# A change to a kernel

A Trainium2 kernel in Tile for eight cores. Each change is traced through the code before it is run; then its result is given, and at the end why.

## The inputs

From the reference program:

~~~python
kernel_name = 'mk_vit_tower_cls_d1_tok_img512_r4_650008'
~~~

The reference program's inputs, by name, type and shape, before any split over the cores:

~~~text
x: bfloat16 [64, 3, 224, 224]
cls_tok: bfloat16 [1, 1, 128]
L0_tok_W_main: bfloat16 [64, 768]
L0_tok_b_main: bfloat16 [64]
L0_tok_W_sx: bfloat16 [16, 768]
L0_tok_b_sx: bfloat16 [16]
L0_tok_W_sy: bfloat16 [16, 768]
L0_tok_b_sy: bfloat16 [16]
L0_tok_ln_g: bfloat16 [128]
L0_tok_ln_b: bfloat16 [128]
L0_attn_w_qkv: bfloat16 [384, 128]
L0_attn_w_proj: bfloat16 [128, 128]
L0_attn_b_proj: bfloat16 [128]
L0_ffn_router_w: bfloat16 [64, 128]
L0_ffn_bias: bfloat16 [64]
L0_ffn_shared_w_gate: bfloat16 [2, 64, 128]
L0_ffn_shared_w_up: bfloat16 [2, 64, 128]
L0_ffn_shared_w_down: bfloat16 [2, 128, 64]
L0_ffn_w_gate: bfloat16 [64, 64, 128]
L0_ffn_w_up: bfloat16 [64, 64, 128]
L0_ffn_w_down: bfloat16 [64, 128, 64]
~~~

## The kernel

This version passes the check below.

~~~python
import numpy as np
import ml_dtypes
import concourse.bass as bass
from concourse import mybir
BF = mybir.dt.bfloat16
F16 = mybir.dt.float16
F32 = mybir.dt.float32
AF = mybir.ActivationFunctionType
ALU = mybir.AluOpType
AX = mybir.AxisListType
PSUM = bass.MemoryType.PSUM
T = 394
S = 197
CAP = 2364.0
DELTA = 8.0
GROUP = [list(range(8))]
TS = (0, 98, 197, 295)
RS = (0, 98, 197, 295)
def input_shard_spec():
    return {}
def _consts():
    I = np.eye(128, dtype=np.float32)
    C = I - 1.0 / 128
    M = [C.copy()] + [np.zeros((128, 128), np.float32) for _ in range(4)]
    for o in range(16):
        M[1][80 + o] = C[64 + o]
        M[2][64 + o] = C[80 + o]
        M[3][112 + o] = C[96 + o]
        M[4][96 + o] = C[112 + o]
    sel = np.zeros((128, 128), np.float32)
    for r in range(128):
        sel[r // 2, r] = 1.0
    cn = np.zeros((128, 2), np.float32)
    cn[0:98, 0] = 1.0
    cn[0:99, 1] = 1.0
    R = np.zeros((128, 128), np.float32)
    R[:80, :80] = I[:80, :80]
    R[64:80, 80:96] = np.eye(16)
    R[96:112, 96:112] = np.eye(16)
    R[96:112, 112:128] = np.eye(16)
    M.append(R @ C)
    h = np.concatenate(M + [I, sel, cn], 1).astype(np.float16)
    ones = np.full((128, 128), 1.0 / 128, np.float32)
    b = np.concatenate([I, ones, np.ones((128, 32), np.float32)], 1).astype(ml_dtypes.bfloat16)
    f = np.zeros((128, 4), np.float32)
    f[:, 0] = 1e-5
    f[16::32, 1] = 1.0
    w = np.zeros((8, 8), np.float16)
    for p in range(8):
        w[p, :p] = 1.0
    return h, b, f, w
def kernel(tc, ins, outs):
    nc = tc.nc
    out = outs[0]
    with (
        tc.tile_pool(name="cst", bufs=1) as cst,
        tc.tile_pool(name="img", bufs=2) as img,
        tc.tile_pool(name="wk", bufs=4) as wk,
        tc.tile_pool(name="st", bufs=4) as st,
        tc.tile_pool(name="moe", bufs=3) as mo,
        tc.tile_pool(name="a2p", bufs=8) as a2p,
        tc.tile_pool(name="xp", bufs=3) as xp,
        tc.tile_pool(name="pep", bufs=3) as pep,
        tc.tile_pool(name="pgu", bufs=2, space=PSUM) as pgu,
        tc.tile_pool(name="pfr", bufs=4, space=PSUM) as pfr,
    ):
        _body(tc, nc, ins, out, cst, img, wk, st, mo, a2p, xp, pep, pgu, pfr)
def _body(tc, nc, ins, out, cst, img, wk, st, mo, a2p, xp, pep, pgu, pfr):
    V, A, P, G = nc.vector, nc.scalar, nc.tensor, nc.gpsimd
    pid = nc.sync.partition_id()
    def D(name):
        return ins[name][:]
    ch, cb, cf, cw = _consts()
    h_sb = cst.tile([128, 1026], F16, name="h_sb")
    b_sb = cst.tile([128, 288], BF, name="b_sb")
    f_sb = cst.tile([128, 4], F32, name="f_sb")
    wp_sb = cst.tile([8, 2], F16, name="wp_sb")
    wn = cst.tile([128, 2048], BF, name="wn")
    V.memset(wn[64:128, 0:768], 0.0)
    V.memset(wn[:, 768:1024], 0.0)
    V.memset(wn[:, 1792:2048], 0.0)
    xt = {}
    def load_x(q):
        t = xp.tile([128, 14, 224], BF, name=f"xt{q}", tag="xt")
        for i in range(2):
            for c in range(3):
                src = ins["x"][bass.ds(pid * 2 + (16 * q + i), 1), c, :, :]
                nc.sync.dma_start(
                    out=t[64 * i + 16 * c : 64 * i + 16 * c + 16],
                    in_=src.rearrange("o (ph py) x -> py (o ph) x", py=16),
                )
        xt[q] = t
    load_x(0)
    f2 = "o c y x -> o (c y x)"
    A.dma_start(out=b_sb[:], in_=nc.inline_tensor(cb, name="cb")[:])
    A.dma_start(out=wn[0:64, 0:768], in_=D("L0_tok_W_main").rearrange(f2) if len(ins["L0_tok_W_main"].shape) == 4 else D("L0_tok_W_main"))
    A.dma_start(out=wn[64:80, 0:768], in_=D("L0_tok_W_sx"))
    sy = D("L0_tok_W_sy").rearrange("o (c y) -> o c y", c=3)
    wn3 = wn[:, 0:768].rearrange("o (c y) -> o c y", c=3)
    A.dma_start(out=wn3[96:112, :, 128:256], in_=sy[:, :, 0:128])
    A.dma_start(out=wn3[112:128, :, 0:128], in_=sy[:, :, 128:256])
    G.dma_start(out=h_sb[:], in_=nc.inline_tensor(ch, name="ch")[:])
    G.dma_start(out=f_sb[:], in_=nc.inline_tensor(cf, name="cf")[:])
    A.preload_act_table_set("natural_log_exp_and_others")
    cwd = nc.inline_tensor(cw, name="cw")
    V.memset(wp_sb[:, 1:2], 1.0)
    M = [h_sb[:, 128 * k : 128 * k + 128] for k in range(6)]
    id16, sel = h_sb[:, 768:896], h_sb[0:64, 896:1024]
    idb, onesD, ones32 = b_sb[:, 0:128], b_sb[:, 128:256], b_sb[:, 256:288]
    epsc, onec = f_sb[:, 0:1], f_sb[:, 1:2]
    vec = cst.tile([128, 8], BF, name="vec")
    vecf = cst.tile([128, 8], F32, name="vecf")
    def col(ap):
        return ap.unsqueeze(1)
    V.memset(vec[:], 0.0)
    G.dma_start(out=vec[0:64, 0:1], in_=col(D("L0_tok_b_main")))
    G.dma_start(out=vec[64:80, 0:1], in_=col(D("L0_tok_b_sx")))
    G.dma_start(out=vec[96:112, 0:1], in_=col(D("L0_tok_b_sy")))
    G.dma_start(out=vec[:, 1:2], in_=col(D("L0_tok_ln_g")))
    G.dma_start(out=vec[:, 2:3], in_=col(D("L0_tok_ln_b")))
    G.dma_start(out=vec[:, 3:4], in_=col(D("L0_attn_b_proj")))
    G.dma_start(out=vec[:, 4:5], in_=D("cls_tok").rearrange("a b d -> d (a b)"))
    V.tensor_copy(out=vecf[:], in_=vec[:])
    qkv_n = cst.tile([128, 3, 128], BF, name="qkv_n")
    G.dma_start(out=qkv_n[:], in_=D("L0_attn_w_qkv").rearrange("(t o) d -> o t d", t=3))
    pr_n = cst.tile([128, 128], BF, name="pr_n")
    G.dma_start(out=pr_n[:], in_=D("L0_attn_w_proj"))
    rw_n = cst.tile([64, 128], BF, name="rw_n")
    G.dma_start(out=rw_n[:], in_=D("L0_ffn_router_w"))
    rb = cst.tile([100, 64], BF, name="rb")
    G.dma_start(out=rb[:], in_=D("L0_ffn_bias").partition_broadcast(100))
    load_x(1)
    load_x(2)
    wn3g = cst.tile([128, 2, 4, 128], BF, name="wn3g")
    wn3d = cst.tile([128, 64, 8], BF, name="wn3d")
    for t, n in enumerate(("gate", "up")):
        src = D("L0_ffn_w_" + n).rearrange("e (c h k) d -> c e h k d", c=8, h=2)[bass.ds(pid, 1)]
        for h_ in range(2):
            nc.sync.dma_start(out=wn3g[h_::2, t].rearrange("e k d -> e (k d)"), in_=src[:, :, h_].rearrange("o e k d -> (o e) (k d)"))
    nc.sync.dma_start(out=wn3d[:], in_=D("L0_ffn_w_down").rearrange("e d (c f) -> c d e f", c=8)[bass.ds(pid, 1)].rearrange("o d e f -> (o d) e f"))
    sh_n = cst.tile([128, 3, 128], BF, name="sh_n")
    for t, n in enumerate(("gate", "up")):
        nc.sync.dma_start(out=sh_n[:, t], in_=D("L0_ffn_shared_w_" + n).rearrange("e f d -> (e f) d"))
    nc.sync.dma_start(out=sh_n[:, 2].rearrange("d (e f) -> d e f", e=2), in_=D("L0_ffn_shared_w_down").rearrange("e d f -> d e f"))
    load_x(3)
    nc.sync.dma_start(out=wp_sb[:, 0:1], in_=cwd[bass.ds(pid, 1), :].rearrange("o r -> r o"))
    bc = cst.tile([128, 1], F32, name="bc")
    vec16 = cst.tile([128, 1], F16, name="vec16")
    V.tensor_copy(out=vec16[:], in_=vec[:, 0:1])
    def bank(dt=F32):
        return pfr.tile([128, 512 if dt == F32 else 1024], dt, name="pb", tag="pb")
    def bank2():
        return pgu.tile([128, 2, 512], F32, name="p2", tag="p2")
    wt = cst.tile([128, 16, 128], BF, name="wt")
    V.memset(wt[:], 0.0)
    wtp = [bank(BF), bank(BF)]
    V.tensor_copy(out=wn[:, 1024:1792], in_=wn[:, 0:768])
    wnv = wn[:].rearrange("o (y x) -> o y x", x=16)
    for px in range(16):
        P.transpose(wtp[px // 8][:, 128 * (px % 8) : 128 * (px % 8) + 128], wnv[:, :, px], idb)
    for k in range(2):
        v = wtp[k][:].rearrange("p (x o) -> p x o", o=128)
        V.tensor_copy(out=wt[:, 8 * k : 8 * k + 8, 0:64], in_=v[:, :, 0:64])
        A.copy(out=wt[:, 8 * k : 8 * k + 8, 96:128], in_=v[:, :, 96:128])
        if k == 0:
            A.copy(out=wt[:, 8:16, 64:80], in_=v[:, :, 64:80])
        else:
            A.copy(out=wt[:, 0:8, 80:96], in_=v[:, :, 64:80])
    pb = bank()
    P.matmul(pb[:, 0:1], M[5], vec16[:], start=True, stop=True)
    V.tensor_copy(out=bc[:], in_=pb[:, 0:1])
    wq = cst.tile([128, 128], BF, name="wq")
    wkz = cst.tile([128, 2, 4, 2, 16], BF, name="wkz")
    wv = cst.tile([128, 128], BF, name="wv")
    wpr = cst.tile([128, 128], BF, name="wpr")
    rwT = cst.tile([128, 64], BF, name="rwT")
    rbf = cst.tile([100, 64], F32, name="rbf")
    G.memset(wkz[:], 0.0)
    def attn_weights():
        pb = bank(BF)
        for t in range(3):
            P.transpose(pb[:, 128 * t : 128 * t + 128], qkv_n[:, t, :], idb)
        P.transpose(pb[:, 384:512], pr_n[:], idb)
        P.transpose(pb[:, 512:576], rw_n[:], idb[0:64, 0:64])
        V.tensor_copy(out=wq[:], in_=pb[:, 0:128])
        kv4 = pb[:, 128:256].rearrange("o (j r d) -> o j r d", j=4, r=2)
        for r in range(2):
            V.tensor_copy(out=wkz[:, r, :, r], in_=kv4[:, :, r])
        A.copy(out=wv[:], in_=pb[:, 256:384])
        A.copy(out=wpr[:], in_=pb[:, 384:512])
        V.tensor_copy(out=rwT[:], in_=pb[:, 512:576])
        G.tensor_copy(out=rbf[:], in_=rb[:])
    wmy = cst.tile([128, 12, 128], BF, name="wmy")
    wall = cst.tile([128, 8, 12, 128], BF, name="wall")
    wsh = cst.tile([128, 3, 128], BF, name="wsh")
    def moe_weights():
        pa, pb = bank(BF), bank(BF)
        for t in range(2):
            for k in range(4):
                P.transpose(pa[:, 128 * (4 * t + k) : 128 * (4 * t + k) + 128], wn3g[:, t, k, :], idb)
        wdf = wn3d[:].rearrange("d e f -> d (e f)")
        for k in range(4):
            P.transpose(pb[:, 128 * k : 128 * k + 128], wdf[:, k::4], idb)
        for k in range(3):
            P.transpose(pb[:, 512 + 128 * k : 640 + 128 * k], sh_n[:, k, :], idb)
        V.tensor_copy(out=wmy[:, 0:8].rearrange("p b c -> p (b c)"), in_=pa[:])
        A.copy(out=wmy[:, 8:12].rearrange("p b c -> p (b c)"), in_=pb[:, 0:512])
        V.tensor_copy(out=wsh[:, 0:2].rearrange("p b c -> p (b c)"), in_=pb[:, 512:768])
        V.tensor_scalar(out=wsh[:, 2], in0=pb[:, 768:896], scalar1=0.5, scalar2=None, op0=ALU.mult)
        wf = wall[:].rearrange("p r b c -> p r (b c)")
        with tc.collective(replica_groups=GROUP, shared_outs=[wf], sems=1) as cc:
            (recv,) = cc.sems
            inc = cc.remote_dma_broadcast_einops(wf, wmy[:].rearrange("p b c -> p (b c)"), remote_sem=recv, repeat="R p f -> S p R f")
            cc.wait_inc(recv, inc, acquire=[wf])
    KP = 456
    qk = [cst.tile([128, 3, KP], F16, name=f"qk_{i}") for i in range(4)]
    v17 = [cst.tile([128, 4, 8, 17], F16, name=f"v17_{i}") for i in range(4)]
    hns = [cst.tile([128, KP], F16, name=f"hn_{i}") for i in range(4)]
    for i in range(4):
        G.memset(qk[i][:, :, T:KP], 0.0)
        G.memset(hns[i][:, T:KP], 0.0)
        G.memset(v17[i][:, :, :, 16:17], 1.0)
    ztot = cst.tile([128, 4, 2, 16], F32, name="ztot")
    zer = cst.tile([64, T], F16, name="zer")
    G.memset(zer[:], 0.0)
    onesr = h_sb[0:100, 1024:1026]
    allc = [cst.tile([8, 64], F16, name=f"allc{q}") for q in range(4)]
    KT = ((0, 128), (128, 69))
    def rstd_of(sq, n):
        pv = bank()
        P.matmul(pv[:, 0:n], onesD, sq, start=True, stop=True)
        ln = img.tile([128, T], F32, name="ln", tag="ln")
        A.activation(out=ln[:, 0:n], in_=pv[:, 0:n], func=AF.Ln, bias=epsc)
        rs = wk.tile([128, T], F16, name="rs", tag="rs")
        A.activation(out=rs[:, 0:n], in_=ln[:, 0:n], func=AF.Exp, scale=-0.5)
        return rs
    def center(src, dt, act=False):
        pc = bank()
        P.matmul(pc[:, 0:T], M[0], src, start=True, stop=True)
        hc = wk.tile([128, T], dt, name="hc", tag="hc" if dt == F16 else "hc32")
        V.tensor_copy(out=hc[:], in_=pc[:, 0:T])
        sq = wk.tile([128, T], BF, name="sq", tag="sq")
        if act:
            A.activation(out=sq[:], in_=pc[:, 0:T], func=AF.Square)
        else:
            G.tensor_tensor(out=sq[:], in0=hc[:], in1=hc[:], op=ALU.mult)
        return hc, sq
    res = {}
    scored = [0]
    def front(q):
        x = xt[q]
        pf = bank2()
        for px in range(16):
            for i in range(2):
                P.matmul(
                    pf[:, i, 0:196].rearrange("p (a b) -> p a b", a=14),
                    wt[64 * i : 64 * i + 48, px, :],
                    x[64 * i : 64 * i + 48, :, px::16],
                    start=px == 0,
                    stop=px == 15,
                    tile_position=(64 * i, 0),
                )
        fs = wk.tile([128, 2, 14, 14], F16, name="fs", tag="fs")
        V.tensor_copy(out=fs[:].rearrange("p i a b -> p i (a b)"), in_=pf[:, :, 0:196])
        yield 3.5
        pt = bank()
        ptv = pt[:, 0:392].rearrange("p (i a b) -> p i a b", i=2, a=14)
        for i in range(2):
            P.matmul(ptv[:, i], M[0], fs[:, i], start=True, stop=False)
            P.matmul(ptv[:, i, :, 0:13], M[1], fs[:, i, :, 1:14], start=False, stop=False)
            P.matmul(ptv[:, i, :, 1:14], M[2], fs[:, i, :, 0:13], start=False, stop=False)
            P.matmul(ptv[:, i, 0:13, :], M[3], fs[:, i, 1:14, :], start=False, stop=False)
            P.matmul(ptv[:, i, 1:14, :], M[4], fs[:, i, 0:13, :], start=False, stop=True)
        t0 = wk.tile([128, 392], F16, name="t0", tag="t0")
        V.tensor_scalar(out=t0[:], in0=pt[:, 0:392], scalar1=bc[:], scalar2=None, op0=ALU.add)
        sq = wk.tile([128, T], BF, name="sq", tag="sq")
        if q < 2:
            A.activation(out=sq[:, 0:392], in_=pt[:, 0:392], func=AF.Square, bias=bc[:])
        else:
            G.tensor_tensor(out=sq[:, 0:392], in0=t0[:], in1=t0[:], op=ALU.mult)
        yield 4.0
        rs = rstd_of(sq[:, 0:392], 392)
        t1 = wk.tile([128, 2, 196], F16, name="t1", tag="t1")
        V.tensor_tensor(out=t1[:].rearrange("p i n -> p (i n)"), in0=t0[:], in1=rs[:, 0:392], op=ALU.mult)
        h = wk.tile([128, 2, S], F16, name="h", tag="h")
        V.tensor_scalar(out=h[:, :, 1:S], in0=t1[:], scalar1=vecf[:, 1:2], scalar2=vecf[:, 2:3], op0=ALU.mult, op1=ALU.add)
        V.tensor_copy(out=h[:, :, 0], in_=vecf[:, 4:5].to_broadcast([128, 2]))
        hf = h[:].rearrange("p i n -> p (i n)")
        yield 2.3
        hn = hns[q]
        hc, sq = center(hf, F16, q < 2)
        yield 2.3
        rs = rstd_of(sq[:], T)
        V.tensor_tensor(out=hn[:, 0:T], in0=hc[:], in1=rs[:], op=ALU.mult)
        yield 2.2
        for t, w in enumerate((wq[:], wkz[:, 0], wkz[:, 1])):
            pa = bank()
            P.matmul(pa[:, 0:T], w if t == 0 else w.rearrange("p j a d -> p (j a d)"), hn[:, 0:T], start=True, stop=True)
            V.tensor_copy(out=qk[q][:, t, 0:T], in_=pa[:, 0:T])
        pb = bank()
        for c in range(4):
            o = S * (c // 2) + 128 * (c % 2)
            P.matmul(pb[:, 128 * c : 128 * c + 128], hn[:, o : o + 128], wv[:], start=True, stop=True)
        V.tensor_copy(out=v17[q][:, :, :, 0:16], in_=pb[:].rearrange("p (c h d) -> p c h d", c=4, d=16))
        yield 2.8
        ot = wk.tile([128, 2, 2, 8, 16], F16, name="ot", tag="ot")
        pes = [None, None]
        def scores(i, kt):
            k0, n = KT[kt]
            if kt == 0:
                pes[i] = pep.tile([128, 2, 8, 198], BF, name="pe", tag="pe")
            pe = pes[i]
            for jj in range(2):
                ps = bank2()
                for r in range(2):
                    for b in range(2):
                        j = 2 * jj + b
                        rw = slice(32 * j, 32 * j + 32)
                        P.matmul(ps[:, b, 198 * r : 198 * r + 198], qk[q][rw, 1 + r, S * i + k0 : S * i + k0 + 128], qk[q][rw, 0, S * i : S * i + 198], start=True, stop=True, tile_position=(32 * j, 0))
                A.activation(out=pe[0:n, kt, 4 * jj : 4 * jj + 4].rearrange("p (b r) s -> p b (r s)", b=2), in_=ps[0:n, :, 0:396], func=AF.Exp, scale=0.25)
        def outer(i):
            pe = pes[i]
            po = bank()
            for h_ in range(8):
                for qt in range(2):
                    o0 = 136 * qt + 17 * h_
                    for kt, (k0, n) in enumerate(KT):
                        P.matmul(po[:, o0 : o0 + 17], pe[0:n, kt, h_, 70 * qt : 70 * qt + 128], v17[q][0:n, 2 * i + kt, h_, :], start=kt == 0, stop=kt == 1)
            pov = po[:, 0:272].rearrange("p (c d) -> p c d", d=17)
            V.tensor_copy(out=ztot[:, q, i], in_=pov[:, :, 16])
            rz = wk.tile([128, 16], F32, name="rz", tag="rz")
            V.reciprocal(out=rz[:], in_=ztot[:, q, i])
            V.tensor_tensor(out=ot[:, i].rearrange("p t h d -> p (t h) d"), in0=pov[:, :, 0:16], in1=rz[:].unsqueeze(2).to_broadcast([128, 16, 16]), op=ALU.mult)
        scores(0, 0)
        yield 1.5
        scores(0, 1)
        yield 1.5
        scores(1, 0)
        yield 0.8
        outer(0)
        yield 0.8
        scores(1, 1)
        scored[0] += 2
        yield 2.0
        outer(1)
        yield 2.0
        pq = bank(F16)
        for i in range(2):
            for qt in (1, 0):
                c = 198 * i + 70 * qt
                P.transpose(pq[:, c : c + 128], ot[:, i, qt].rearrange("p h d -> p (h d)"), id16)
        o16 = wk.tile([128, 2, S], F16, name="o16", tag="o16")
        A.copy(out=o16[:], in_=pq[:, 0:396].rearrange("p (i s) -> p i s", i=2)[:, :, 0:S])
        yield 1.2
        pp = bank()
        P.matmul(pp[:, 0:T], wpr[:], o16[:].rearrange("p i s -> p (i s)"), start=True, stop=True)
        h2 = st.tile([128, T], F16, name="h2", tag="h2")
        V.scalar_tensor_tensor(out=h2[:], in0=pp[:, 0:T], scalar=vecf[:, 3:4], in1=hf, op0=ALU.add, op1=ALU.add)
        yield 1.0
        y = st.tile([128, T + 2], F16, name="y", tag="y")
        G.memset(y[:, T : T + 2], 0.0)
        hc, sq = center(h2[:], F32)
        yield (2.3, "V3")
        rs = rstd_of(sq[:], T)
        V.tensor_tensor(out=y[:, 0:T], in0=hc[:], in1=rs[:], op=ALU.mult)
        res[f"y{q}"] = y
        res[f"h{q}"] = h2
        gB = st.tile([128, T], BF, name="gB", tag="gB")
        res[f"g{q}"] = gB
        yield 2.3
        pr = bank()
        for t in range(4):
            P.matmul(pr[0:100, 64 * t : 64 * t + 64], y[:, RS[t] : RS[t] + 100], rwT[:], start=True, stop=True)
        lg = wk.tile([100, 4, 64], F32, name="lg", tag="lg")
        V.tensor_tensor(out=lg[:], in0=pr[0:100, 0:256].rearrange("p (t e) -> p t e", t=4), in1=rbf[:].unsqueeze(1).to_broadcast([100, 4, 64]), op=ALU.add)
        m8 = wk.tile([100, 4, 8], F32, name="m8", tag="m8")
        for t in range(4):
            V.max(out=m8[:, t], in_=lg[:, t])
        gm = wk.tile([100, 2, 4, 64], F16, name="gm", tag="gm")
        em = wk.tile([100, 4, 64], F32, name="em", tag="em")
        V.tensor_tensor(out=gm[:, 1], in0=lg[:], in1=m8[:, :, 5:6].to_broadcast([100, 4, 64]), op=ALU.is_ge)
        yield 1.5 if q == 0 else 4.0
        pc = bank()
        for t in range(4):
            P.matmul(pc[0:1, 0:64], onesr[:, t % 2 : t % 2 + 1], gm[:, 1, t], start=t == 0, stop=t == 3)
        cnt = wk.tile([1, 64], F16, name="cnt", tag="cnt")
        V.tensor_copy(out=cnt[:], in_=pc[0:1, 0:64])
        with tc.collective(replica_groups=GROUP, shared_outs=[allc[q][:]], sems=1) as cc:
            (recv,) = cc.sems
            inc = cc.remote_dma_broadcast_einops(allc[q][:], cnt[:], remote_sem=recv, repeat="R p f -> S (R p) f")
            cc.wait_inc(recv, inc, acquire=[allc[q][:]])
        yield (2.0, "X")
        G.tensor_tensor(out=em[:], in0=lg[:], in1=m8[:, :, 0:1].to_broadcast([100, 4, 64]), op=ALU.subtract)
        A.activation(out=em[:], in_=em[:], func=AF.Exp)
        den = wk.tile([100, 3, 4], F32, name="den", tag="den")
        V.tensor_reduce(out=den[:, 0], in_=em[:], axis=AX.X, op=ALU.add)
        G.tensor_tensor(out=em[:], in0=em[:], in1=gm[:, 1], op=ALU.mult)
        V.tensor_reduce(out=den[:, 1], in_=em[:], axis=AX.X, op=ALU.add)
        V.scalar_tensor_tensor(out=den[:, 1], in0=den[:, 0], scalar=1e-9, in1=den[:, 1], op0=ALU.mult, op1=ALU.add)
        V.reciprocal(out=den[:, 2], in_=den[:, 1])
        G.tensor_tensor(out=gm[:, 0], in0=em[:], in1=den[:, 2].unsqueeze(2).to_broadcast([100, 4, 64]), op=ALU.mult)
        yield 3.0 if q == 0 else 5.0
        pg = bank(F16)
        pgv = pg[0:64, 0:800].rearrange("p (s i n) -> p s i n", s=2, i=2)
        for s in (1, 0):
            for t in range(4):
                n = 98 + 2 * (t % 2)
                P.transpose(pgv[:, s, t // 2, 98 * (t % 2) : 98 * (t % 2) + n], gm[0:n, s, t, :], id16[0:n, 0:n])
        rk = img.tile([64, T], F32, name="rk", tag="rk")
        V.tensor_tensor_scan(out=rk[:, 0:S], data0=pgv[:, 1, 0, 0:S], data1=zer[:, 0:S], initial=0.0, op0=ALU.add, op1=ALU.add)
        V.tensor_tensor_scan(out=rk[:, S:T], data0=pgv[:, 1, 1, 0:S], data1=zer[:, 0:S], initial=rk[:, S - 1 : S], op0=ALU.add, op1=ALU.add)
        yield 2.0 if q == 0 else 4.0
        po = bank()
        for p in range(q + 1):
            P.matmul(po[0:64, 0:1], allc[p][:], wp_sb[:, 0:1] if p == q else wp_sb[:, 1:2], start=p == 0, stop=p == q)
        lim = wk.tile([64, 1], F32, name="lim", tag="lim")
        V.tensor_scalar(out=lim[:], in0=po[0:64, 0:1], scalar1=-1.0, scalar2=CAP, op0=ALU.mult, op1=ALU.add)
        gk = wk.tile([64, T], F16, name="gk", tag="gk")
        V.scalar_tensor_tensor(out=gk[:].rearrange("p (i n) -> p i n", i=2), in0=rk[:].rearrange("p (i n) -> p i n", i=2), scalar=lim[:], in1=pgv[:, 0, :, 0:S], op0=ALU.is_le, op1=ALU.mult)
        yield 1.0 if q == 0 else 4.0
        pgb = bank()
        P.matmul(pgb[:, 0:T], sel, gk[:], start=True, stop=True)
        V.tensor_copy(out=gB[:], in_=pgb[:, 0:T])
    obuf = cst.tile([99, 4, 4, 128], BF, name="obuf")
    ogat = [cst.tile([128, 8, 512], BF, name=f"ogat{i}") for i in range(2)]
    accs = {}
    def moe_up(q, k):
        y, gB = res[f"y{q}"], res[f"g{q}"]
        ws = [wsh[:, t] for t in range(3)] if k == 0 else [wall[:, (k - 1) // 4, 4 * t + (k - 1) % 4] for t in range(3)]
        if k % 3 < 2:
            p2 = bank2()
            pG, pU = p2[:, 0], p2[:, 1]
        else:
            pG, pU = bank(), bank()
        P.matmul(pG[:, 0:T], ws[0], y[:, 0:T], start=True, stop=True)
        P.matmul(pU[:, 0:T], ws[1], y[:, 0:T], start=True, stop=True)
        s = mo.tile([128, T], BF, name="s", tag="s")
        A.activation(out=s[:], in_=pG[:, 0:T], func=AF.Silu)
        heavy = k % 2 == 1
        if heavy:
            u = mo.tile([128, T], BF, name="u", tag="u")
            A.copy(out=u[:], in_=pU[:, 0:T])
            uin = u[:]
        else:
            uin = pU[:, 0:T]
        a1 = (a2p if k == 0 else mo).tile([128, T], BF, name="a1", tag="a2" if k == 0 else "a1")
        V.tensor_tensor(out=a1[:], in0=s[:], in1=uin, op=ALU.mult)
        a2 = a1
        if k > 0:
            a2 = a2p.tile([128, T], BF, name="a2", tag="a2")
            e = V if heavy else G
            e.tensor_tensor(out=a2[:], in0=a1[:], in1=gB[:], op=ALU.mult)
        return ws[2], a2
    def moe_down(q, k, wd, a2):
        if k == 0:
            accs[q] = bank()
        P.matmul(accs[q][:, 0:T], wd, a2[:], start=k == 0, stop=k == 32)
    def moe_sum(q):
        h2 = res[f"h{q}"]
        acc = accs[q]
        oT = mo.tile([128, T + 2], BF, name="oT", tag="oT")
        G.memset(oT[:, T : T + 2], 0.0)
        V.tensor_tensor(out=oT[:, 0:T], in0=acc[:, 0:T], in1=h2[:], op=ALU.add)
        res[f"o{q}"] = oT
    def moe_out(q):
        oT = res[f"o{q}"]
        po = bank(BF)
        for t in range(4):
            P.transpose(po[0:99, 128 * t : 128 * t + 128], oT[:, t : t + 393 : 4], idb)
        ob = obuf[:, q].rearrange("p t d -> p (t d)")
        A.copy(out=ob, in_=po[0:99, 0:512])
        og = ogat[q % 2][0:99]
        with tc.collective(replica_groups=GROUP, shared_outs=[og], sems=1) as cc:
            (recv,) = cc.sems
            inc = cc.remote_dma_broadcast_einops(og, ob, remote_sem=recv, repeat="R p f -> S p R f")
            cc.wait_inc(recv, inc, acquire=[og])
        of = out[:, :, :].rearrange("b s d -> (b s) d")[q * 3152 : (q + 1) * 3152].rearrange("(r s) d -> s r d", r=8)
        nc.sync.dma_start(out=of[0:392].rearrange("(p t) r d -> p r t d", t=4).rearrange("p r t d -> p r (t d)"), in_=og[0:98])
        nc.sync.dma_start(out=of[392:394].rearrange("t r d -> r t d").rearrange("r t d -> r (t d)").unsqueeze(0), in_=og[98:99, :, 0:256])
    LAG = 5
    OUT_LAG = 5
    step = [0]
    def moe_all():
        pend, outs_due = [], []
        for q in range(4):
            for k in range(33):
                pend.append((q, k) + moe_up(q, k))
                if len(pend) > LAG:
                    e = pend.pop(0)
                    moe_down(*e)
                    if e[1] == 32:
                        moe_sum(e[0])
                        outs_due.append((step[0] + OUT_LAG, e[0]))
                if outs_due and outs_due[0][0] <= step[0]:
                    moe_out(outs_due.pop(0)[1])
                step[0] += 1
                yield 0.62
        for e in pend:
            moe_down(*e)
        moe_sum(3)
        moe_out(3)
    fr = [front(q) for q in range(4)]
    nxt = [None] * 4
    vt = [DELTA * q for q in range(4)]
    SLOTS = (12, 26, 40, 54)
    manual = {mybir.EngineType.PE, mybir.EngineType.Activation}
    with tc.manual_schedule(engines=manual):
        live = set(range(4))
        parked = {}
        loaded = prepared = started = False
        switched = [None]
        moe_gen, mvt = moe_all(), None
        moe_live = True
        while live or parked or moe_live:
            if not loaded and (min(vt[i] for i in live) if live else 99) >= 3.0:
                attn_weights()
                loaded = True
            if not prepared and (min(vt[i] for i in live) if live else 99) >= 14.0:
                moe_weights()
                prepared = True
            if not started and scored[0] == 8 and 0 not in live:
                started, mvt = True, min(vt[i] for i in live) if live else 0.0
            for q in list(parked):
                if step[0] >= parked[q]:
                    if switched[0] != parked[q]:
                        switched[0] = parked[q]
                        A.preload_act_table_set("natural_log_exp_and_others")
                    del parked[q]
                    live.add(q)
                    vt[q] = mvt - 0.01 * (4 - q)
            cand = [(vt[i], i) for i in live]
            if started and moe_live:
                cand.append((mvt, 4))
            if not cand:
                break
            v, q = min(cand)
            if q == 4:
                d = next(moe_gen, None)
                if d is None:
                    moe_live = False
                else:
                    mvt += d
                continue
            d = next(fr[q], None)
            if d is None:
                live.discard(q)
                continue
            if isinstance(d, tuple):
                d, nm = d
                if started:
                    live.discard(q)
                    parked[q] = next(x for x in SLOTS if x > step[0] + 3)
            vt[q] += d
~~~

## The check

Each version is built for the chip and then run in the instruction-level simulator with its race detector on. The run must end, and the outputs must be finite and agree with the reference within bounds. A version can fail by a data race, a semaphore race, a deadlock, NaN or inf, wrong values, a read of memory that it has not written, or a refusal by the build. The simulator fills memory that was never written with NaN and refuses most reads of bytes that still belong to an earlier tile. Tile gives a tile its slot at its first write; tiles of one tag take their slots in the order in which the code first writes them, while other ready work may be reordered; a deadlock over slots is found when the kernel is built. The race detector takes semaphore waits and drains, with what follows from them, as order. Queue order serves between TensorE's matmuls and transposes, except in the row-tile case below; on another engine it does not order a compute instruction's write after an earlier compute instruction's read, whatever the distance. It also counts as data races, when nothing orders them, two engines on one PSUM bank and 32-partition quadrant, reads included; two matmuls from different row tiles of one tiling mode into one bank and quadrant; and two Pool instructions in which different Q7 cores both read or both write the same 16 partitions, the cores being counted from each operand's start partition. A wait on an engine's compute instruction covers its earlier compute instructions. Most reads of SBUF or PSUM bytes last written under another tensor's name are refused, padding included.

## Change 1, to the kernel above

~~~diff
--- before.py
+++ after.py
@@ -12,7 +12,7 @@
 T = 394
 S = 197
 CAP = 2364.0
-DELTA = 8.0
+DELTA = 6.0
 GROUP = [list(range(8))]
 TS = (0, 98, 197, 295)
 RS = (0, 98, 197, 295)
@@ -54,6 +54,7 @@
     out = outs[0]
     with (
         tc.tile_pool(name="cst", bufs=1) as cst,
+        tc.tile_pool(name="cst1", bufs=1) as cst1,
         tc.tile_pool(name="img", bufs=2) as img,
         tc.tile_pool(name="wk", bufs=4) as wk,
         tc.tile_pool(name="st", bufs=4) as st,
@@ -64,8 +65,8 @@
         tc.tile_pool(name="pgu", bufs=2, space=PSUM) as pgu,
         tc.tile_pool(name="pfr", bufs=4, space=PSUM) as pfr,
     ):
-        _body(tc, nc, ins, out, cst, img, wk, st, mo, a2p, xp, pep, pgu, pfr)
-def _body(tc, nc, ins, out, cst, img, wk, st, mo, a2p, xp, pep, pgu, pfr):
+        _body(tc, nc, ins, out, cst, cst1, img, wk, st, mo, a2p, xp, pep, pgu, pfr)
+def _body(tc, nc, ins, out, cst, cst1, img, wk, st, mo, a2p, xp, pep, pgu, pfr):
     V, A, P, G = nc.vector, nc.scalar, nc.tensor, nc.gpsimd
     pid = nc.sync.partition_id()
     def D(name):
@@ -222,6 +223,8 @@
         G.memset(v17[i][:, :, :, 16:17], 1.0)
     ztot = cst.tile([128, 4, 2, 16], F32, name="ztot")
     zer = cst.tile([64, T], F16, name="zer")
+    nhalf = cst.tile([100, 4], F32, name="nhalf")
+    G.memset(nhalf[:], -0.5)
     G.memset(zer[:], 0.0)
     onesr = h_sb[0:100, 1024:1026]
     allc = [cst.tile([8, 64], F16, name=f"allc{q}") for q in range(4)]
@@ -237,20 +240,25 @@
     def center(src, dt, act=False):
         pc = bank()
         P.matmul(pc[:, 0:T], M[0], src, start=True, stop=True)
-        hc = wk.tile([128, T], dt, name="hc", tag="hc" if dt == F16 else "hc32")
+        hc = (wk if dt == F16 else img).tile([128, T], dt, name="hc", tag="hc" if dt == F16 else "hc32")
         V.tensor_copy(out=hc[:], in_=pc[:, 0:T])
-        sq = wk.tile([128, T], BF, name="sq", tag="sq")
+        sq = wk.tile([128, T + 2], BF, name="sq", tag="sq")
+        if dt == F32:
+            G.memset(sq[:, T : T + 2], 0.0)
         if act:
-            A.activation(out=sq[:], in_=pc[:, 0:T], func=AF.Square)
-        else:
-            G.tensor_tensor(out=sq[:], in0=hc[:], in1=hc[:], op=ALU.mult)
+            A.activation(out=sq[:, 0:T], in_=pc[:, 0:T], func=AF.Square)
+        else:
+            G.tensor_tensor(out=sq[:, 0:T], in0=hc[:], in1=hc[:], op=ALU.mult)
         return hc, sq
     res = {}
+    begun = []
     scored = [0]
     def front(q):
         x = xt[q]
         pf = bank2()
         for px in range(16):
+            if px == 8:
+                yield 1.6
             for i in range(2):
                 P.matmul(
                     pf[:, i, 0:196].rearrange("p (a b) -> p a b", a=14),
@@ -262,7 +270,7 @@
                 )
         fs = wk.tile([128, 2, 14, 14], F16, name="fs", tag="fs")
         V.tensor_copy(out=fs[:].rearrange("p i a b -> p i (a b)"), in_=pf[:, :, 0:196])
-        yield 3.5
+        yield 1.9
         pt = bank()
         ptv = pt[:, 0:392].rearrange("p (i a b) -> p i a b", i=2, a=14)
         for i in range(2):
@@ -273,7 +281,7 @@
             P.matmul(ptv[:, i, 1:14, :], M[4], fs[:, i, 0:13, :], start=False, stop=True)
         t0 = wk.tile([128, 392], F16, name="t0", tag="t0")
         V.tensor_scalar(out=t0[:], in0=pt[:, 0:392], scalar1=bc[:], scalar2=None, op0=ALU.add)
-        sq = wk.tile([128, T], BF, name="sq", tag="sq")
+        sq = wk.tile([128, T + 2], BF, name="sq", tag="sq")
         if q < 2:
             A.activation(out=sq[:, 0:392], in_=pt[:, 0:392], func=AF.Square, bias=bc[:])
         else:
@@ -290,7 +298,7 @@
         hn = hns[q]
         hc, sq = center(hf, F16, q < 2)
         yield 2.3
-        rs = rstd_of(sq[:], T)
+        rs = rstd_of(sq[:, 0:T], T)
         V.tensor_tensor(out=hn[:, 0:T], in0=hc[:], in1=rs[:], op=ALU.mult)
         yield 2.2
         for t, w in enumerate((wq[:], wkz[:, 0], wkz[:, 1])):
@@ -360,9 +368,25 @@
         y = st.tile([128, T + 2], F16, name="y", tag="y")
         G.memset(y[:, T : T + 2], 0.0)
         hc, sq = center(h2[:], F32)
-        yield (2.3, "V3")
-        rs = rstd_of(sq[:], T)
-        V.tensor_tensor(out=y[:, 0:T], in0=hc[:], in1=rs[:], op=ALU.mult)
+        yield 2.3
+        if not begun:
+            rs = rstd_of(sq[:, 0:T], T)
+            V.tensor_tensor(out=y[:, 0:T], in0=hc[:], in1=rs[:], op=ALU.mult)
+        else:
+            pv = bank()
+            for t in range(4):
+                P.matmul(pv[0:100, t : t + 1], sq[:, RS[t] : RS[t] + 100], onesD[:, 0:1], start=True, stop=True)
+            va = wk.tile([100, 2, 4], F32, name="va", tag="va")
+            V.tensor_scalar(out=va[:, 0], in0=pv[0:100, 0:4], scalar1=1e-5, scalar2=None, op0=ALU.add)
+            G.tensor_tensor(out=va[:, 1], in0=va[:, 0], in1=nhalf[:], op=ALU.pow)
+            rb_ = cst1.tile([100, 4, 128], F16, name="rb_", tag="rb_")
+            A.copy(out=rb_[:], in_=va[:, 1].unsqueeze(2).to_broadcast([100, 4, 128]))
+            yield 5.0
+            ps = bank()
+            for t in range(4):
+                n = 98 + t % 2
+                P.matmul(ps[:, RS[t] : RS[t] + n], rb_[0:n, t, :], id16[0:n, 0:n], start=True, stop=True)
+            V.tensor_tensor(out=y[:, 0:T], in0=hc[:], in1=ps[:, 0:T], op=ALU.mult)
         res[f"y{q}"] = y
         res[f"h{q}"] = h2
         gB = st.tile([128, T], BF, name="gB", tag="gB")
@@ -389,9 +413,17 @@
             (recv,) = cc.sems
             inc = cc.remote_dma_broadcast_einops(allc[q][:], cnt[:], remote_sem=recv, repeat="R p f -> S (R p) f")
             cc.wait_inc(recv, inc, acquire=[allc[q][:]])
-        yield (2.0, "X")
+        yield 2.0
         G.tensor_tensor(out=em[:], in0=lg[:], in1=m8[:, :, 0:1].to_broadcast([100, 4, 64]), op=ALU.subtract)
-        A.activation(out=em[:], in_=em[:], func=AF.Exp)
+        if not begun:
+            A.activation(out=em[:], in_=em[:], func=AF.Exp)
+        else:
+            th = cst1.tile([100, 4, 64], F32, name="th", tag="th")
+            A.activation(out=th[:], in_=em[:], func=AF.Tanh, scale=0.5)
+            G.tensor_scalar(out=em[:], in0=th[:], scalar1=1.0, scalar2=None, op0=ALU.add)
+            V.tensor_scalar(out=th[:], in0=th[:], scalar1=-1.0, scalar2=1.0, op0=ALU.mult, op1=ALU.add)
+            V.reciprocal(out=th[:], in_=th[:])
+            G.tensor_tensor(out=em[:], in0=em[:], in1=th[:], op=ALU.mult)
         den = wk.tile([100, 3, 4], F32, name="den", tag="den")
         V.tensor_reduce(out=den[:, 0], in_=em[:], axis=AX.X, op=ALU.add)
         G.tensor_tensor(out=em[:], in0=em[:], in1=gm[:, 1], op=ALU.mult)
@@ -500,18 +532,14 @@
         moe_sum(3)
         moe_out(3)
     fr = [front(q) for q in range(4)]
-    nxt = [None] * 4
     vt = [DELTA * q for q in range(4)]
-    SLOTS = (12, 26, 40, 54)
     manual = {mybir.EngineType.PE, mybir.EngineType.Activation}
     with tc.manual_schedule(engines=manual):
         live = set(range(4))
-        parked = {}
         loaded = prepared = started = False
-        switched = [None]
         moe_gen, mvt = moe_all(), None
         moe_live = True
-        while live or parked or moe_live:
+        while live or moe_live:
             if not loaded and (min(vt[i] for i in live) if live else 99) >= 3.0:
                 attn_weights()
                 loaded = True
@@ -519,15 +547,8 @@
                 moe_weights()
                 prepared = True
             if not started and scored[0] == 8 and 0 not in live:
+                begun.append(1)
                 started, mvt = True, min(vt[i] for i in live) if live else 0.0
-            for q in list(parked):
-                if step[0] >= parked[q]:
-                    if switched[0] != parked[q]:
-                        switched[0] = parked[q]
-                        A.preload_act_table_set("natural_log_exp_and_others")
-                    del parked[q]
-                    live.add(q)
-                    vt[q] = mvt - 0.01 * (4 - q)
             cand = [(vt[i], i) for i in live]
             if started and moe_live:
                 cand.append((mvt, 4))
@@ -545,9 +566,4 @@
             if d is None:
                 live.discard(q)
                 continue
-            if isinstance(d, tuple):
-                d, nm = d
-                if started:
-                    live.discard(q)
-                    parked[q] = next(x for x in SLOTS if x > step[0] + 3)
-            vt[q] += d
+            vt[q] += d * (1.6 if started else 1.0)
~~~

### Trace

1. Hunks, in order.
- `DELTA` 8.0 → 6.0: start offsets of the four fronts.
- New pool `cst1` (bufs=1), passed into `_body`.
- `nhalf` [100,4] F32, memset to -0.5 by Pool.
- `center`: F32 `hc` moves to `img` (2 slots, tag `hc32`); `sq` becomes [128,396] with its two last columns zeroed in the F32 case.
- `begun` list; a `yield 1.6` at `px == 8` while `pf` (tag `p2`) is open; the later yield becomes 1.9.
- `sq` of the patch stage widened; `rstd_of(sq[:, 0:T], T)`.
- LN2: an alternative path when `begun`: `pv`, `va`, `rb_` (`cst1`), a `yield 5.0`, `ps`.
- Softmax: Tanh path with `th` (`cst1`) when `begun`.
- Scheduler: parking, `SLOTS` and the Exp/Ln preload removed; after the start every front delay is scaled by 1.6.

2. Space. `hc32` goes from 4 to 2 slots of 1576 B, saving 3152 B. Added are `rb_` 1024 B, `th` 1024 B, `va` 4 × 32 B, `nhalf` 16 B and a few bytes in `sq`. Even with padding the total shrinks.

3. Shapes of the LN2 path. `sq[:, RS[t] : RS[t] + 100]` ends at 395 for t=3, inside 396; columns 394 and 395 are written by `G.memset(sq[:, T : T + 2], 0.0)` under the same name. `pv[0:100, t:t+1]` gets the mean of squares per token; rows 0..99 are all written, so `va` is fully defined, the padding row being 1e-5, whose power -0.5 is about 316 and fits F16. `ps[:, RS[t]:RS[t]+n]` with n = 98, 99, 98, 99 covers 0..393. Each matmul there has `start=True` on its own columns; the Trainium skill's PSUM page says this flag clears bits over the bank, not data, so earlier columns survive. Pool reads only SBUF (`va`, `nhalf`). The Trainium skill does not list which engines take `pow`; nothing printed decides it.

4. Does Tanh give the exponential? With t = tanh(x/2), (1+t)/(1-t) = e^x; x ≤ 0, so 1-t lies in [1,2] and the reciprocal is finite. `th` is fully written by ACT before its Pool and Vector uses. The maths holds.

5. Does `pf` held across a yield starve tag `p2`? Front 3 opens `pf` at 18.0 and closes it at 19.6; front 0 runs `scores(0, 1)` at 18.6, which takes two `bank2()` tiles in turn. One slot stays free, and each `ps` is emptied by its own `A.activation` before the next needs it. A strict ring would fail, but `accs[q]` is already held through 33 steps while other `pb` tiles come and go, so slots come from a free set. No cycle. The two `i` halves of `pf` lie in separate banks and their bits persist across the yield.

6. Virtual times before the start. Segment starts relative to a front's offset: patch 0 and 1.6, shifts 3.5, LN1 7.5, centre 9.8, `hn` 12.1, qkv 14.3, scores 17.1, 18.6, 20.1, `outer(0)` 20.9, `scores(1,1)` 21.7, `outer(1)` 23.7, `pq` 25.7, `pp` 26.9, centre 27.9, `y` 30.2, logits 32.5. Front 0 then continues: counts 34.0, exp 36.0, `rk` 39.0, `gk` 41.0, `gB` 42.0. Front 3 passes `scored[0] += 2` at 18 + 21.7 = 39.7, so `scored[0] == 8` holds when front 0 ends at 42.0. Next segments then: front 1 counts at 6 + 36.5 = 42.5; front 2 `y` at 12 + 30.2 = 42.2; front 3 `pq` at 18 + 25.7 = 43.7. Hence `mvt` = 42.2.

7. Do `rb_` (1 slot) and `hc32` (2 slots) close a cycle between ACT and PE, whose orders are manual? Front 2 writes `rb_` at 42.2 and reads it at 42.2 + 5.0 × 1.6 = 50.2. Front 3: `pp` 45.62, centre 47.22, `rb_` written 50.90, read 58.90. The second `rb_` write comes 0.70 after the first's matmuls in program order, so its wait points backward. `hc32`: front 2 holds one from 39.9 to 50.2 and front 3 one from 47.22 to 58.9, two live at most. No deadlock there, by a narrow margin.

8. PSUM tag `pb`: `pgv` is held from `rk` to `gk`: front 1 53.7–60.1, front 2 71.48–77.88, front 3 80.18–86.58, never overlapping. With one `accs[q]`, two of four banks remain, enough for `pG, pU`.

9. The removed parking decided when `gB` gets written relative to the MoE stream. Does the new timing still write it before use? `moe_up` fetches `res[f"g{q}"]`, registered right after `y`, so the lookup succeeds. For k > 0 it runs `e.tensor_tensor(out=a2[:], in0=a1[:], in1=gB[:], op=ALU.mult)`. The only writer is `V.tensor_copy(out=gB[:], in_=pgb[:, 0:T])` in the front's last segment.

10. Front 1 after the start: counts 42.5; exp 42.5 + 3.2 = 45.7; `rk` 45.7 + 8.0 = 53.7; `gk` 53.7 + 6.4 = 60.1; `gB` 60.1 + 6.4 = 66.5. The MoE generator advances `mvt += d` with d = 0.62, unscaled. Step n runs at 42.2 + 0.62n. First steps: (0,0) 42.2, (0,1) 42.82; `g0` was written at 42.0, good. Middle: (0,32) at 62.04. Then (1,0) at 62.66, which uses no `gB`, and (1,1), step 34, at 42.2 + 21.08 = 63.28.

11. 63.28 is below 66.5, so `moe_up(1, 1)` is traced before front 1's `gB` write. Steps (1,1) to (1,6) all read `gB` first; (1,6) falls at 66.38. Could dependency tracking repair that? Tile derives order from the traced accesses: at that read there is no earlier write of this `gB` tile, so no read-after-write edge exists, and the tile has not received a slot. The read takes bytes never written under that name. The four `st` slots do not matter here.

12. The old timing as cross-check: front 1 resumed at slot 12 and needed 5 + 4 + 4 = 13 unscaled units: 7.44 + 13 = 20.4 after the start, under 21.08. The new one needs 66.5 - 42.2 = 24.3, which is over.

13. Remaining fronts: front 2 reaches `gB` at 84.28 while (2,1), step 67, runs at 83.74, also too early; front 3 writes at 92.98 before step 100 at 104.2, in time.

14. Ranking: the early `gB` read is fixed by the Python trace order and is certain on every schedule. It precedes any question of numbers. The narrow `rb_` reuse closes. Forecast: failure by a read of a tile not yet written; a builder that objects in another form is the smaller possibility.

Verdict before the run: it reads memory that it has not written, or goes out of bounds (chance of passing: 4 in 100).

### Result

The version read memory that it had not written, or went out of bounds.

~~~text
concourse.bass_interp.WorkerFailure: Worker process crashed during simulation: 1 (exit code 1), 2 (exit code 1), 3 (exit code 1), 4 (exit code 1), 6 (exit code 1), 7 (exit code 1), 8 (exit code 1)
Worker 1 raised RuntimeError: Attempt to read data for sbuf tensor gB_1160 (id: 140) accessed memory that's uninitialized
(The other workers' errors are in this exception's `raised`, and on stderr.)
~~~

## Trying a fix

Steps 9 to 11 found this fault: likely the unwritten `gB_1160` in the message is front 1's gate tile, read by `moe_up(1, 1)`. Step 13 names the same slip for front 2. A repair must keep each expert stream behind its own front; a gate in the scheduler covers both.

~~~diff
--- before.py
+++ after.py
@@ -551,5 +551,5 @@
                 started, mvt = True, min(vt[i] for i in live) if live else 0.0
             cand = [(vt[i], i) for i in live]
-            if started and moe_live:
+            if started and moe_live and step[0] // 33 not in live:
                 cand.append((mvt, 4))
             if not cand:
~~~

`step[0] // 33` is the front of the next MoE step, and a front leaves `live` only after tracing its `gB` write. A gated step always leaves a live candidate, so the loop cannot break early. Step 33 waits from 62.66 to 66.5 and step 66 from 83.12 to 84.28; front times stay. No tile is added. The changed PE order could still expose a slot cycle, and the Tanh and `pow` numerics are untested, but a pass is likely. Chance of passing: 84 in 100.

The patched version passed the check.

The run confirms that holding the MoE steps of each front `q` (two images) until that front has left `live` cures the fault; the patched version was not run on a chip. The timing changes, Tanh and `pow` stay. The hold orders slightly more than needed: steps 33 and 66 read no `gB`, yet wait too, and give up some interleaving in the traced order. A delay factor of at most about 1.38 would by the arithmetic also restore the order; no run tested it.

## Why change 1 failed

The deciding rule comes from the code: the generators' trace order is program order, so a read traced before its only writer has no earlier write to depend on.

Before the change, delays were unscaled. Front 1 wrote `gB` at 59.5, against step 34 at 67.28. In the failing version `vt[q] += d * (1.6 if started else 1.0)` stretches 2 + 5 + 4 + 4 = 15 to 24; unscaled, that write would come at 57.5, in time.

A chip would be harmed too (not run): `a1` would be multiplied by whatever bytes lay there, and `a2` would hold the wrong product.

The trace in hindsight. The forecast was right. Steps 10 and 11 decided it, and 66.5 against 63.28 recounts. Step 12 is false in "front 1 resumed at slot 12". In the passing kernel front 1 ran its counts and reached `(2.0, "X")` at 8 + 36.5 = 44.5, before front 3's scores at 45.7 allowed the start, so it was never parked. It wrote `gB` 13.3 after `mvt` began at 46.2, not 20.4. The conclusion, in time, still stands. Step 13's second late write, 84.28 against 83.74, recounts; the patched version removes it by the same hold. The first run reached simulation, which settles for that version the deadlock doubts of steps 5, 7 and 8 and the build's acceptance of `pow` in step 3; the patched version's pass settles them for its own order, and the values as well.

To carry over. When a change rescales the delays or start times by which generators are interleaved into one trace, recompute for each consumer step the time of its producer's write; where a Python dictionary hands over the tile, a successful lookup does not show that the tile has been written.
